# A change to a kernel

A Trainium2 kernel in Tile. Each change is traced through the code before it is run; then its result is given, and at the end why.

## The reference

~~~python
import numpy as np
import jax
import jax.numpy as jnp
def _softmax(x, axis=-1):
    return jax.nn.softmax(x, axis=axis)
def _gelu(x):
    return jax.nn.gelu(x, approximate=True)
def _silu(x):
    return jax.nn.silu(x)
def _sigmoid(x):
    return jax.nn.sigmoid(x)
def _layernorm(x, axis=-1, eps=1e-05):
    m = jnp.mean(x, axis=axis, keepdims=True)
    v = jnp.var(x, axis=axis, keepdims=True)
    return (x - m) / jnp.sqrt(v + eps)
def _scatter_add(tgt, idx, src, axis=0):
    return tgt.at[idx].add(src)
def _segment_sum(src, seg, n):
    return jax.ops.segment_sum(src, seg, n)
kernel_name = 'mk_prb_d1_jaxref_r4_628b53'
def setup_inputs(seed: int=0):
    np.random.seed(seed)
    _w = jnp.asarray
    def _L0_attn_setup():
        import jax, jax.numpy as jnp
        import numpy as np
        import math
        E = 512
        H = 16
        D = E // H
        def _alibi_slopes(n):
            def pow2_slopes(n):
                start = 2 ** (-2 ** (-(math.log2(n) - 3)))
                return [start * start ** i for i in range(n)]
            if math.log2(n).is_integer():
                return pow2_slopes(n)
            c = 2 ** math.floor(math.log2(n))
            return pow2_slopes(c) + _alibi_slopes(2 * c)[::2][:n - c]
        def _alibi_bias(seq_len):
            slopes = jnp.asarray(_alibi_slopes(H), dtype=jnp.float32)
            pos = jnp.arange(seq_len)
            rel = jnp.abs(pos[None, :] - pos[:, None]).astype(jnp.float32)
            return -slopes[:, None, None] * rel[None, :, :]
        key = jax.random.key(seed)
        ks = jax.random.split(key, 5)
        B, S = (2, 512)
        scale = 1.0 / math.sqrt(E)
        x = jax.random.normal(ks[0], (B, S, E), dtype=jnp.float32)
        Wq = jax.random.normal(ks[1], (E, E), dtype=jnp.float32) * scale
        Wk = jax.random.normal(ks[2], (E, E), dtype=jnp.float32) * scale
        Wv = jax.random.normal(ks[3], (E, E), dtype=jnp.float32) * scale
        Wo = jax.random.normal(ks[4], (E, E), dtype=jnp.float32) * scale
        z = jnp.zeros((E,), dtype=jnp.float32)
        return {'x': x, 'Wq': Wq, 'bq': z, 'Wk': Wk, 'bk': z, 'Wv': Wv, 'bv': z, 'Wo': Wo, 'bo': z}
    _L0_attn_in = _L0_attn_setup()
    def _L0_ffn_setup():
        import jax, jax.numpy as jnp
        import numpy as np
        TOP_K = 2
        key = jax.random.key(seed)
        k1, k2, k3, k4 = jax.random.split(key, 4)
        B, S, H, I, E = (2, 256, 512, 352, 8)
        hidden_states = jax.random.normal(k1, (B, S, H), dtype=jnp.float32)
        gate_w = jax.random.normal(k2, (E, H), dtype=jnp.float32) * (1.0 / np.sqrt(H))
        w1 = jax.random.normal(k3, (E, 2 * I, H), dtype=jnp.float32) * (1.0 / np.sqrt(H))
        w2 = jax.random.normal(k4, (E, H, I), dtype=jnp.float32) * (1.0 / np.sqrt(I))
        return {'hidden_states': hidden_states, 'gate_w': gate_w, 'w1': w1, 'w2': w2}
    _L0_ffn_in = _L0_ffn_setup()
    _d = {'L0_attn_x': _L0_attn_in['x'], 'L0_attn_Wq': _L0_attn_in['Wq'], 'L0_attn_bq': _L0_attn_in['bq'], 'L0_attn_Wk': _L0_attn_in['Wk'], 'L0_attn_bk': _L0_attn_in['bk'], 'L0_attn_Wv': _L0_attn_in['Wv'], 'L0_attn_bv': _L0_attn_in['bv'], 'L0_attn_Wo': _L0_attn_in['Wo'], 'L0_attn_bo': _L0_attn_in['bo'], 'L0_ffn_gate_w': _L0_ffn_in['gate_w'], 'L0_ffn_w1': _L0_ffn_in['w1'], 'L0_ffn_w2': _L0_ffn_in['w2']}
    _x0 = _d['L0_attn_x']
    _d['L0_attn_x'] = jax.random.normal(jax.random.fold_in(jax.random.key(seed), 1), (4, 1024, 512), dtype=_x0.dtype)
    del _x0
    return _d
def reference(L0_attn_x, L0_attn_Wq, L0_attn_bq, L0_attn_Wk, L0_attn_bk, L0_attn_Wv, L0_attn_bv, L0_attn_Wo, L0_attn_bo, L0_ffn_gate_w, L0_ffn_w1, L0_ffn_w2):
    def _L0_attn_ref(x, Wq, bq, Wk, bk, Wv, bv, Wo, bo):
        import jax, jax.numpy as jnp
        import numpy as np
        import math
        E = 512
        H = 16
        D = E // H
        def _alibi_slopes(n):
            def pow2_slopes(n):
                start = 2 ** (-2 ** (-(math.log2(n) - 3)))
                return [start * start ** i for i in range(n)]
            if math.log2(n).is_integer():
                return pow2_slopes(n)
            c = 2 ** math.floor(math.log2(n))
            return pow2_slopes(c) + _alibi_slopes(2 * c)[::2][:n - c]
        def _alibi_bias(seq_len):
            slopes = jnp.asarray(_alibi_slopes(H), dtype=jnp.float32)
            pos = jnp.arange(seq_len)
            rel = jnp.abs(pos[None, :] - pos[:, None]).astype(jnp.float32)
            return -slopes[:, None, None] * rel[None, :, :]
        B, S, _ = x.shape
        def proj(W, b):
            return (x @ W.T + b).reshape(B, S, H, D).transpose(0, 2, 1, 3)
        q = proj(Wq, bq)
        k = proj(Wk, bk)
        v = proj(Wv, bv)
        scores = jnp.einsum('bhqd,bhkd->bhqk', q, k) / math.sqrt(D)
        causal = jnp.triu(jnp.ones((S, S), dtype=bool), k=1)
        scores = jnp.where(causal[None, None], -jnp.inf, scores)
        scores = scores + _alibi_bias(S)[None]
        probs = jax.nn.softmax(scores, axis=-1)
        out = jnp.einsum('bhqk,bhkd->bhqd', probs, v)
        out = out.transpose(0, 2, 1, 3).reshape(B, S, E)
        return out @ Wo.T + bo
    def _L0_ffn_ref(hidden_states, gate_w, w1, w2):
        import jax, jax.numpy as jnp
        import numpy as np
        TOP_K = 2
        B, S, H = hidden_states.shape
        E = gate_w.shape[0]
        T = B * S
        x = hidden_states.reshape(T, H)
        logits = jnp.einsum('th,eh->te', x, gate_w)
        probs = jax.nn.softmax(logits, axis=-1)
        topw, sel = jax.lax.top_k(probs, TOP_K)
        topw = topw / jnp.sum(topw, axis=-1, keepdims=True)
        combine = jnp.zeros((T, E), dtype=x.dtype).at[jnp.arange(T)[:, None], sel].add(topw)
        gate_up = jnp.einsum('th,eoh->eto', x, w1)
        g, u = jnp.split(gate_up, 2, axis=-1)
        act = jax.nn.silu(g) * u
        expert_out = jnp.einsum('eti,ehi->eth', act, w2)
        out = jnp.einsum('eth,te->th', expert_out, combine)
        return out.reshape(B, S, H)
    x = L0_attn_x
    xn = _layernorm(x, axis=-1)
    x = x + _L0_attn_ref(xn, L0_attn_Wq, L0_attn_bq, L0_attn_Wk, L0_attn_bk, L0_attn_Wv, L0_attn_bv, L0_attn_Wo, L0_attn_bo) + _L0_ffn_ref(xn, L0_ffn_gate_w, L0_ffn_w1, L0_ffn_w2)
    return x
_drawn_inputs = setup_inputs
def setup_inputs(seed=0):
    import zlib
    import numpy as np
    out = dict(_drawn_inputs(seed))
    spreads = {'L0_attn_bq': (0.0, 0.389),
     'L0_attn_bk': (0.0, 0.8),
     'L0_attn_bv': (0.0, 0.1),
     'L0_attn_bo': (0.0, 0.1)}
    factors = {}
    for name, (base, spread) in spreads.items():
        noise = np.random.default_rng([zlib.crc32(name.encode()), seed]).standard_normal(out[name].shape)
        drawn = base * np.exp(spread * noise) if base else spread * noise
        out[name] = jnp.asarray(drawn.astype(out[name].dtype))
    for name, factor in factors.items():
        out[name] = (out[name] * factor).astype(out[name].dtype)
    return out
~~~

## The kernel

This version passes the check below. Lines that stand in the diff are not repeated here, as marked.

~~~python
import math
from contextlib import ExitStack
import concourse.bass as bass
import concourse.tile as tile
from concourse import mybir
# ... lines 6 to 11 stand in the diff
PSUM = bass.MemoryType.PSUM
P = 128
EPS = 1e-5
MASKED = 1e30
HUGE = 3e38
def alibi_slopes(n):
    start = 2 ** (-(2 ** (-(math.log2(n) - 3))))
    return [start * start**i for i in range(n)]
@with_exitstack
def kernel_body(
    ctx: ExitStack,
    tc: tile.TileContext,
    x: bass.AP,
    wqT: bass.AP,
    bq: bass.AP,
    wkT: bass.AP,
    bk: bass.AP,
    wvT: bass.AP,
    bv: bass.AP,
    woT: bass.AP,
    bo: bass.AP,
    gateT: bass.AP,
    w1T: bass.AP,
    w2T: bass.AP,
    out: bass.AP,
    B: int,
):
    nc = tc.nc
    T, E = x.shape
    S = T // B
    H = 16
    D = E // H
    HC = P // D
# ... lines 45 to 67 stand in the diff
    nc.scalar.dma_start(gate_sb, gateT.rearrange("(c p) n -> p c n", p=P))
    bq_sb = const.tile([P, NC], F32, tag="bq", name="bq_sb")
    bk_sb = const.tile([P, NC], F32, tag="bk", name="bk_sb")
    nc.scalar.dma_start(bq_sb, bq.rearrange("(c p) -> p c", p=P))
    nc.scalar.dma_start(bk_sb, bk.rearrange("(c p) -> p c", p=P))
    bv_sb = const.tile([P, E], F32, tag="bv", name="bv_sb")
    bo_sb = const.tile([P, E], F32, tag="bo", name="bo_sb")
    nc.scalar.dma_start(bv_sb, bv.partition_broadcast(P))
    nc.scalar.dma_start(bo_sb, bo.partition_broadcast(P))
    qscale = const.tile([P, NC], F32, tag="qscale", name="qscale")
    for h in range(H):
        p0 = (h % HC) * D
        nc.gpsimd.memset(
            qscale[p0 : p0 + D, h // HC : h // HC + 1], -1.0 / (math.sqrt(D) * slopes[h])
        )
    logits = const.tile([P, NT, NE], F32, tag="logits", name="logits")
    with tc.tile_pool(name="ln", bufs=3) as ln, tc.tile_pool(
# ... lines 85 to 119 stand in the diff
        for t in range(NT):
            nc.vector.max(top[:, t, :], logits[:, t, :])
            nc.vector.max_index(idx[:, t, :], top[:, t, :], logits[:, t, :])
        idf = ln.tile([P, NT, 2], F32, tag="idf", name="idf", bufs=1)
        nc.vector.tensor_copy(idf, idx[:, :, 0:2])
        iota = ln.tile([P, NE], F32, tag="iota", name="iota", bufs=1)
        nc.gpsimd.iota(
            iota, pattern=[[1, NE]], base=0, channel_multiplier=0, allow_small_or_imprecise_dtypes=True
        )
        ex = ln.tile([P, NT, 1], F32, tag="ex", name="ex", bufs=1)
        share = ln.tile([P, NT, 2], F32, tag="share", name="share", bufs=1)
        nc.vector.tensor_tensor(ex, top[:, :, 1:2], top[:, :, 0:1], ALU.subtract)
        nc.scalar.activation(ex, ex, AF.Exp)
        nc.vector.tensor_scalar(share[:, :, 0:1], ex, 1.0, None, ALU.add)
        nc.vector.reciprocal(share[:, :, 0:1], share[:, :, 0:1])
        nc.vector.tensor_tensor(share[:, :, 1:2], share[:, :, 0:1], ex, ALU.mult)
        pick = ln.tile([P, NT, NE], F32, tag="pick", name="pick", bufs=1)
        for j, dst in enumerate((comb, pick)):
            nc.vector.tensor_tensor(
                dst,
                iota.unsqueeze(1).to_broadcast([P, NT, NE]),
                idf[:, :, j : j + 1].to_broadcast([P, NT, NE]),
                ALU.is_equal,
            )
            nc.vector.tensor_tensor(
                dst, dst, share[:, :, j : j + 1].to_broadcast([P, NT, NE]), ALU.mult
            )
# ... lines 147 to 157 stand in the diff
            pattern=[[-1, S]],
            base=S - P,
            channel_multiplier=1,
            allow_small_or_imprecise_dtypes=True,
        )
        nc.gpsimd.affine_select(
            out=rel,
            in_=rel,
            compare_op=ALU.is_ge,
            fill=MASKED,
            base=S - P,
# ... lines 169 to 359 stand in the diff
                y = ps_y.tile([P, E], F32, tag="y", name=f"ye_{e}_{t}")
                for f, (_, m) in enumerate(FCH):
                    nc.tensor.matmul(
                        y,
                        lhsT=act[:m, f, n * P : (n + 1) * P],
                        rhs=w2[:m, f, :],
                        start=(f == 0),
# ... lines 367 to 376 stand in the diff
            w2 = we.tile([P, NF, E], F32, tag="w2", name=f"w2_{e}")
            nc.sync.dma_start(w1, w1T[e].rearrange("(c p) f -> p c f", p=P))
# ... lines 379 to 385 stand in the diff
                    pu = ps_u.tile([P, TB], F32, tag="u", name=f"pu_{e}_{tb}_{f}")
                    for ps, w0 in ((pg, f0), (pu, FI + f0)):
                        for c in range(NC):
# ... lines 389 to 395 stand in the diff
                    sg = mo.tile([P, TB], F32, tag="sg", name=f"sg_{e}_{tb}_{f}", bufs=3)
                    nc.scalar.activation(sg[:m, :], pg[:m, :], AF.Silu)
                    nc.vector.tensor_tensor(act[:m, f, :], sg[:m, :], pu[:m, :], ALU.mult)
                if pending is not None:
                    down(*pending)
                pending = (e, tb, act, w2)
        down(*pending)
def kernel(**inputs):
    import numpy as _np
    import concourse.bacc as _bacc
    import concourse.tile as _tile
    from concourse import mybir as _mybir
    from concourse.bass_utils import run_bass_kernel_spmd as _run
    x = _np.asarray(inputs["L0_attn_x"])
    B, S, E = x.shape
    def turned(name):
        a = _np.asarray(inputs[name])
        return _np.ascontiguousarray(_np.swapaxes(a, -1, -2))
    laid = {
        "x": _np.ascontiguousarray(x.reshape(B * S, E)),
        "wqT": turned("L0_attn_Wq"),
        "bq": _np.ascontiguousarray(inputs["L0_attn_bq"]),
        "wkT": turned("L0_attn_Wk"),
        "bk": _np.ascontiguousarray(inputs["L0_attn_bk"]),
        "wvT": turned("L0_attn_Wv"),
        "bv": _np.ascontiguousarray(inputs["L0_attn_bv"]),
        "woT": turned("L0_attn_Wo"),
        "bo": _np.ascontiguousarray(inputs["L0_attn_bo"]),
        "gateT": turned("L0_ffn_gate_w"),
        "w1T": turned("L0_ffn_w1"),
        "w2T": turned("L0_ffn_w2"),
    }
    nc = _bacc.Bacc("TRN2", target_bir_lowering=False, num_devices=1)
    arrays, args = {}, []
    for name, a in laid.items():
        arrays[f"in_{name}"] = a
        args.append(
            nc.dram_tensor(f"in_{name}", a.shape, _mybir.dt.from_np(a.dtype), kind="ExternalInput").ap()
        )
    args.append(nc.dram_tensor("out_0", (B * S, E), F32, kind="ExternalOutput").ap())
    with _tile.TileContext(nc) as tc:
        kernel_body(tc, *args, B=B)
    r = _run(nc, [arrays], core_ids=[0])
    return r.results[0]["out_0"].reshape(B, S, E)
~~~

## The check

Each version is built for the chip and then run in the instruction-level simulator with its race detector on. The run must end, and the outputs must be finite and agree with the reference within bounds. A version can fail by a data race, a semaphore race, a deadlock, NaN or inf, wrong values, a read of memory that it has not written, or a refusal by the build. The simulator fills memory that was never written with NaN and refuses most reads of bytes that still belong to an earlier tile. Tile gives a tile its slot at its first write; tiles of one tag take their slots in the order in which the code first writes them, while other ready work may be reordered; a deadlock over slots is found when the kernel is built.

## Change 1, to the kernel above

~~~diff
--- before.py
+++ after.py
@@ -6,6 +6,7 @@
 from concourse.masks import make_identity
 from concourse._compat import with_exitstack
 F32 = mybir.dt.float32
+BF16 = mybir.dt.bfloat16
 U32 = mybir.dt.uint32
 AF = mybir.ActivationFunctionType
 ALU = mybir.AluOpType
@@ -45,23 +46,27 @@
     NC = E // P
     NT = T // P
     ST = S // P
+    QB = 512
+    NQ = S // QB
+    QT = QB // P
     NE = gateT.shape[1]
     FI = w2T.shape[1]
     slopes = alibi_slopes(H)
     const = ctx.enter_context(tc.tile_pool(name="const", bufs=1))
-    acc = const.tile([P, NT, E], F32, tag="acc", name="acc")
-    xnT = const.tile([P, NC, T], F32, tag="xnT", name="xnT")
+    dram = ctx.enter_context(tc.tile_pool(name="dram", bufs=1, space=bass.MemoryType.DRAM))
+    xn_d = [
+        dram.tile([P, NC, LGT * P], F32, name=f"xn_d{g}")
+        for LGT in (4,)
+        for g in range(NT // LGT)
+    ]
+    acc_d = [dram.tile([P, E], F32, name=f"acc_d{t}") for t in range(NT)]
     comb = const.tile([P, NT, NE], F32, tag="comb", name="comb")
     ident = const.tile([P, P], F32, tag="ident", name="ident")
+    identb = const.tile([P, P], BF16, tag="identb", name="identb")
     LG = 4
     x_t = x.rearrange("(g n p) e -> g p n e", p=P, n=LG)
-    for g in range(NT // LG):
-        for n in range(LG) if g == 0 else [None]:
-            src, dst = x_t[g], acc[:, g * LG : (g + 1) * LG, :]
-            if n is not None:
-                src, dst = src[:, n, :], dst[:, n, :]
-            nc.sync.dma_start(dst, src)
     make_identity(nc, ident)
+    nc.vector.tensor_copy(identb, ident)
     eps = const.tile([P, 1], F32, tag="eps", name="eps")
     nc.gpsimd.memset(eps, EPS)
     gate_sb = const.tile([P, NC, NE], F32, tag="gate", name="gate_sb")
@@ -85,35 +90,42 @@
         name="ln_ps", bufs=3, space=PSUM
     ) as ln_ps, tc.tile_pool(name="lg_ps", bufs=2, space=PSUM) as lg_ps:
         for g in range(NT // LG):
+            xg = ln.tile([P, LG, E], F32, tag="xg", name=f"xg{g}")
+            for n in range(LG) if g == 0 else [None]:
+                s_, d_ = x_t[g], xg
+                if n is not None:
+                    s_, d_ = s_[:, n, :], d_[:, n, :]
+                nc.sync.dma_start(d_, s_)
             mv = ln.tile([P, LG, 2], F32, tag="mv", name=f"mv{g}")
             for n in range(LG):
                 t = g * LG + n
                 stats = ln.tile([P, 6], F32, tag="stats", name=f"stats{t}")
-                nc.vector.bn_stats(stats, acc[:, t, :])
+                nc.vector.bn_stats(stats, xg[:, n, :])
                 nc.vector.bn_aggr(mv[:, n, :], stats)
             rstd = ln.tile([P, LG, 1], F32, tag="rstd", name=f"rstd{g}")
             nc.scalar.activation(rstd, mv[:, :, 1:2], AF.Sqrt, bias=eps)
             nc.vector.reciprocal(rstd, rstd)
             plg = lg_ps.tile([P, LG, NE], F32, tag="plg", name=f"plg{g}")
+            xnT = ln.tile([P, NC, LG * P], F32, tag="xnT", name=f"xnT{g}")
             for n in range(LG):
                 t = g * LG + n
                 xn = ln.tile([P, E], F32, tag="xn", name=f"xn{t}")
                 nc.vector.tensor_scalar(
-                    xn, acc[:, t, :], mv[:, n, 0:1], rstd[:, n, :], ALU.subtract, ALU.mult
-                )
-                nc.gpsimd.tensor_tensor(acc[:, t, :], acc[:, t, :], bo_sb, ALU.add)
+                    xn, xg[:, n, :], mv[:, n, 0:1], rstd[:, n, :], ALU.subtract, ALU.mult
+                )
                 ptr = ln_ps.tile([P, NC, P], F32, tag="ptr", name=f"ptr{t}")
                 for c in range(NC):
                     nc.tensor.transpose(ptr[:, c, :], xn[:, c * P : (c + 1) * P], ident)
-                nc.scalar.copy(xnT[:, :, t * P : (t + 1) * P], ptr)
+                nc.scalar.copy(xnT[:, :, n * P : (n + 1) * P], ptr)
                 for c in range(NC):
                     nc.tensor.matmul(
                         plg[:, n, :],
-                        lhsT=xnT[:, c, t * P : (t + 1) * P],
+                        lhsT=xnT[:, c, n * P : (n + 1) * P],
                         rhs=gate_sb[:, c, :],
                         start=(c == 0),
                         stop=(c == NC - 1),
                     )
+            nc.gpsimd.dma_start(xn_d[g], xnT)
             nc.vector.tensor_copy(logits[:, g * LG : (g + 1) * LG, :], plg)
         top = ln.tile([P, NT, 8], F32, tag="top", name="top", bufs=1)
         idx = ln.tile([P, NT, 8], U32, tag="idx", name="idx", bufs=1)
@@ -147,11 +159,10 @@
         nc.vector.tensor_tensor(comb, comb, pick, ALU.add)
     with ExitStack() as actx:
         wp = actx.enter_context(tc.tile_pool(name="wp", bufs=1))
-        qkv = actx.enter_context(tc.tile_pool(name="qkv", bufs=2))
-        sp = actx.enter_context(tc.tile_pool(name="sp", bufs=3))
-        ps_s = actx.enter_context(tc.tile_pool(name="ps_s", bufs=2, space=PSUM))
-        ps_t = actx.enter_context(tc.tile_pool(name="ps_t", bufs=2, space=PSUM))
-        ps_m = actx.enter_context(tc.tile_pool(name="ps_m", bufs=2, space=PSUM))
+        qkv = actx.enter_context(tc.tile_pool(name="qkv", bufs=1))
+        sp = actx.enter_context(tc.tile_pool(name="sp", bufs=2))
+        ps_s = actx.enter_context(tc.tile_pool(name="ps_s", bufs=6, space=PSUM))
+        ps_o = actx.enter_context(tc.tile_pool(name="ps_o", bufs=1, space=PSUM))
         rel = wp.tile([P, S], F32, tag="rel", name="rel")
         nc.gpsimd.iota(
             rel,
@@ -169,191 +180,322 @@
             pattern=[[-1, S]],
             channel_multiplier=1,
         )
-        weights = {}
-        def load_weights(c):
+        NK = ST
+        place = wp.tile([P, NK], F32, tag="place", name="place")
+        nc.gpsimd.iota(
+            place,
+            pattern=[[P, NK]],
+            base=-(S - QB),
+            channel_multiplier=1,
+            allow_small_or_imprecise_dtypes=True,
+        )
+        kbias = wp.tile([P, H, NK], F32, tag="kbias", name="kbias")
+        for h in range(H):
+            nc.gpsimd.tensor_scalar(kbias[:, h, :], place, slopes[h], None, ALU.mult)
+        qplace = wp.tile([P, QT, HC], F32, tag="qplace", name="qplace")
+        nc.gpsimd.iota(
+            qplace,
+            pattern=[[P, QT], [0, HC]],
+            base=0,
+            channel_multiplier=1,
+            allow_small_or_imprecise_dtypes=True,
+        )
+        quarter = wp.tile([P, P], BF16, tag="quarter", name="quarter")
+        nc.gpsimd.memset(quarter, 1.0)
+        ones_b = wp.tile([P, P], BF16, tag="ones_b", name="ones_b")
+        nc.gpsimd.memset(ones_b, 1.0)
+        for h in range(HC):
+            r = slice(h * D, (h + 1) * D)
+            for base, sign in ((3 * D, 1), (-3 * D + D - 1, -1)):
+                nc.gpsimd.affine_select(
+                    out=quarter[r],
+                    in_=quarter[r],
+                    compare_op=ALU.is_ge,
+                    fill=0.0,
+                    base=base,
+                    pattern=[[sign, P]],
+                    channel_multiplier=-sign * D,
+                )
+            nc.gpsimd.memset(quarter[h * D : h * D + 3, :], 0.0)
+        ones_f = wp.tile([P, D], F32, tag="ones_f", name="ones_f")
+        nc.gpsimd.memset(ones_f, 1.0)
+        terms = []
+        for k in range(2):
+            t3 = wp.tile([P, QT, HC, D], BF16, tag=f"terms{k}", name=f"terms{k}")
+            nc.gpsimd.memset(t3, 0.0)
+            for r in range(1, P // D):
+                nc.gpsimd.memset(t3[: r * D, :, :, 3 + r : 4 + r], MASKED)
+            terms.append(t3)
+        wv_sb = wp.tile([P, NC, E], F32, tag="wv", name="wv_sb")
+        wo_sb = wp.tile([P, NC, E], F32, tag="wo", name="wo_sb")
+        nc.sync.dma_start(wv_sb, wvT.rearrange("(i p) o -> p i o", p=P))
+        nc.sync.dma_start(wo_sb, woT.rearrange("(i p) o -> p i o", p=P))
+        units = [(b, c) for b in range(B) for c in range(NC)]
+        xnT, qs, ks, vs, oTs, mTs = {}, {}, {}, {}, {}, {}
+        def load_x(b):
+            for s in range(NQ):
+                t = qkv.tile([P, NC, QB], F32, tag="xnT", name=f"xnT_{b}_{s}", bufs=3)
+                nc.sync.dma_start(t, xn_d[b * NQ + s])
+                xnT[b, s] = t
+        def qk_pieces(b, c):
             cols = slice(c * P, (c + 1) * P)
-            ws = []
-            for name, w in (("wq", wqT), ("wk", wkT), ("wv", wvT)):
-                t = wp.tile([P, NC, P], F32, tag=name, name=f"{name}{c}")
+            if c == 0:
+                load_x(b)
+            ws = {}
+            for name, w in (("q", wqT), ("k", wkT)):
+                t = wp.tile([P, NC, P], F32, tag=f"w{name}", name=f"w{name}_{b}_{c}", bufs=2)
                 nc.sync.dma_start(t, w[:, cols].rearrange("(i p) o -> p i o", p=P))
-                ws.append(t)
-            wo = wp.tile([P, E], F32, tag="wo", name=f"wo{c}", bufs=2)
-            nc.sync.dma_start(wo, woT[cols, :])
-            weights[c] = (*ws, wo)
-        groups = [(c, b) for c in range(NC) for b in range(B)]
-        heads = {}
-        def project(c, b):
-            if b == 0:
-                load_weights(c)
-            wq, wk, wv, _ = weights[c]
-            qT = qkv.tile([P, S], F32, tag="qT", name=f"qT_{c}_{b}")
-            kT = qkv.tile([P, S], F32, tag="kT", name=f"kT_{c}_{b}")
-            v = qkv.tile([P, ST, HC, D + 1], F32, tag="v", name=f"v_{c}_{b}")
-            nc.gpsimd.memset(v[:, :, :, D : D + 1], 1.0)
-            heads[c, b] = (qT, kT, v)
-            def qk_piece(which, w, dst, s0, n):
-                ps = ps_m.tile([P, 512], F32, tag="m", name=f"p{which}_{c}_{b}_{s0}")
+                ws[name] = t
+            def piece(which, s):
+                ps = ps_s.tile([P, QB], F32, tag="s", name=f"p{which}_{b}_{c}_{s}")
                 for i in range(NC):
                     nc.tensor.matmul(
-                        ps[:, :n],
-                        lhsT=w[:, i, :],
-                        rhs=xnT[:, i, b * S + s0 : b * S + s0 + n],
+                        ps,
+                        lhsT=ws[which][:, i, :],
+                        rhs=xnT[b, s][:, i, :],
                         start=(i == 0),
                         stop=(i == NC - 1),
                     )
+                dst = qkv.tile([P, QB], F32, tag=which, name=f"{which}_{b}_{c}_{s}", bufs=5)
                 if which == "q":
                     nc.vector.tensor_scalar(
-                        dst[:, s0 : s0 + n],
-                        ps[:, :n],
-                        bq_sb[:, c : c + 1],
-                        qscale[:, c : c + 1],
-                        ALU.add,
-                        ALU.mult,
-                    )
+                        dst, ps, bq_sb[:, c : c + 1], qscale[:, c : c + 1], ALU.add, ALU.mult
+                    )
+                    qs[b, c, s] = dst
                 else:
-                    nc.scalar.activation(
-                        dst[:, s0 : s0 + n], ps[:, :n], AF.Identity, bias=bk_sb[:, c : c + 1]
-                    )
-            def v_piece(t0, n):
-                ps = ps_m.tile([P, 4, P], F32, tag="m", name=f"pv_{c}_{b}_{t0}")
-                for t in range(n):
-                    tok = b * S + (t0 + t) * P
-                    for i in range(NC):
-                        nc.tensor.matmul(
-                            ps[:, t, :],
-                            lhsT=xnT[:, i, tok : tok + P],
-                            rhs=wv[:, i, :],
-                            start=(i == 0),
-                            stop=(i == NC - 1),
-                        )
-                for t in range(n):
-                    nc.vector.tensor_tensor(
-                        v[:, t0 + t, :, 0:D],
-                        ps[:, t, :].rearrange("p (h d) -> p h d", d=D),
-                        bv_sb[:, c * P : (c + 1) * P].rearrange("p (h d) -> p h d", d=D),
-                        ALU.add,
-                    )
-            for s0 in range(0, S, 512):
-                n = min(512, S - s0)
-                yield lambda s0=s0, n=n: qk_piece("q", wq, qT, s0, n)
-                yield lambda s0=s0, n=n: qk_piece("k", wk, kT, s0, n)
-            for t0 in range(0, ST, 4):
-                yield lambda t0=t0: v_piece(t0, min(4, ST - t0))
-        n_evacuated = 0
-        def evacuate(dst, src):
-            nonlocal n_evacuated
-            n_evacuated += 1
-            if n_evacuated % 2:
-                nc.scalar.copy(dst, src)
-            else:
-                nc.vector.tensor_copy(dst, src)
-        probs, sums = {}, {}
-        def scores(u):
-            c, b, i, h = u
-            qT, kT, _ = heads[c, b]
+                    nc.scalar.activation(dst, ps, AF.Identity, bias=bk_sb[:, c : c + 1])
+                    ks[b, c, s] = dst
+            return [lambda w=w, s=s: piece(w, s) for s in range(NQ) for w in "qk"]
+        def v_pieces(b):
+            def piece(t):
+                ps = ps_s.tile([P, E], F32, tag="s", name=f"pv_{b}_{t}")
+                for i in range(NC):
+                    nc.tensor.matmul(
+                        ps,
+                        lhsT=xnT[b, t // QT][:, i, (t % QT) * P : (t % QT + 1) * P],
+                        rhs=wv_sb[:, i, :],
+                        start=(i == 0),
+                        stop=(i == NC - 1),
+                    )
+                v = qkv.tile([P, E], F32, tag="v", name=f"v_{b}_{t}", bufs=12)
+                nc.vector.tensor_tensor(v, ps, bv_sb, ALU.add)
+                vs[b, t] = v
+            return [lambda t=t: piece(t) for t in range(ST)]
+        def out_pieces(b):
+            def piece(i):
+                t = b * ST + i
+                xr = sp.tile([P, E], F32, tag="xr", name=f"xr{t}")
+                nc.sync.dma_start(xr, x[t * P : (t + 1) * P, :])
+                nc.gpsimd.tensor_tensor(xr, xr, bo_sb, ALU.add)
+                y = ps_s.tile([P, E], F32, tag="s", name=f"y{t}")
+                for c in range(NC):
+                    nc.tensor.matmul(
+                        y,
+                        lhsT=oTs[b, c, i // QT][:, (i % QT) * P : (i % QT + 1) * P],
+                        rhs=wo_sb[:, c, :],
+                        start=(c == 0),
+                        stop=(c == NC - 1),
+                    )
+                nc.vector.tensor_tensor(xr, y, xr, ALU.add)
+                nc.sync.dma_start(acc_d[t], xr)
+            return [lambda i=i: piece(i) for i in range(ST)]
+        M_GROUPS = [
+            (s, i, k0)
+            for s in range(NQ)
+            for i in range(s * QT, (s + 1) * QT)
+            for k0 in range(0, (i + 1) * P, QB)
+        ]
+        S_GROUPS = [(s, j) for s in range(NQ) for j in range((s + 1) * QT)]
+        leasts = {}
+        def largest(b, c, g):
+            s, i, k0 = M_GROUPS[g]
             L = (i + 1) * P
-            r = slice(h * D, (h + 1) * D)
-            ps = ps_s.tile([P, S], F32, tag="s", name=f"s_{c}_{b}_{i}_{h}")
-            for k0 in range(0, L, 512):
-                k1 = min(L, k0 + 512)
+            n = min(QB, L - k0)
+            pss = []
+            for h in range(HC):
+                r = slice(h * D, (h + 1) * D)
+                ps = ps_s.tile([P, QB], F32, tag="s", name=f"m_{b}_{c}_{g}_{h}")
                 nc.tensor.matmul(
-                    ps[:, k0:k1],
-                    lhsT=qT[r, i * P : (i + 1) * P],
-                    rhs=kT[r, k0:k1],
+                    ps[:, :n],
+                    lhsT=qs[b, c, s][r, (i % QT) * P : (i % QT + 1) * P],
+                    rhs=ks[b, c, k0 // QB][r, :n],
                     start=True,
                     stop=True,
                 )
-            slope = slopes[c * HC + h]
-            pr = sp.tile([P, S], F32, tag="pr", name=f"pr_{c}_{b}_{i}_{h}")
-            least = sp.tile([P, 1], F32, tag="least", name=f"least_{c}_{b}_{i}_{h}", bufs=4)
-            nc.vector.tensor_tensor_reduce(
-                out=pr[:, :L],
-                in0=ps[:, :L],
-                in1=rel[:, S - L :],
-                scale=slope,
-                scalar=HUGE,
-                op0=ALU.add,
-                op1=ALU.min,
-                accum_out=least,
-            )
-            nc.scalar.activation(pr[:, :L], pr[:, :L], AF.Exp, bias=least, scale=-1.0)
-            probs[u] = pr
-        def values(u):
-            c, b, i, h = u
-            v = heads[c, b][2]
-            pr = probs.pop(u)
-            if h == 0:
-                sums[c, b, i] = ps_m.tile([P, HC, D + 1], F32, tag="m", name=f"o_{c}_{b}_{i}")
-            o = sums[c, b, i]
-            for j0 in range(0, i + 1, 4):
-                n = min(4, i + 1 - j0)
-                pt = ps_t.tile([P, 4, P], F32, tag="t", name=f"pt_{c}_{b}_{i}_{h}_{j0}")
-                for j in range(n):
-                    nc.tensor.transpose(
-                        pt[:, j, :], pr[:, (j0 + j) * P : (j0 + j + 1) * P], ident
-                    )
-                prT = sp.tile([P, 4, P], F32, tag="prT", name=f"prT_{c}_{b}_{i}_{h}_{j0}", bufs=4)
-                evacuate(prT[:, :n, :], pt[:, :n, :])
-                for j in range(n):
-                    nc.tensor.matmul(
-                        o[:, h, :],
-                        lhsT=prT[:, j, :],
-                        rhs=v[:, j0 + j, h, :],
-                        start=(j0 + j == 0),
-                        stop=(j0 + j == i),
-                    )
-        def output(c, b, i):
-            o = sums.pop((c, b, i))
-            inv = sp.tile([P, HC, 1], F32, tag="inv", name=f"inv_{c}_{b}_{i}", bufs=2)
-            nc.vector.reciprocal(inv, o[:, :, D : D + 1])
-            on = sp.tile([P, P], F32, tag="on", name=f"on_{c}_{b}_{i}", bufs=2)
-            nc.vector.tensor_tensor(
-                on.rearrange("p (h d) -> p h d", d=D),
-                o[:, :, 0:D],
-                inv.to_broadcast([P, HC, D]),
-                ALU.mult,
-            )
-            pt = ps_m.tile([P, P], F32, tag="m", name=f"pot_{c}_{b}_{i}")
-            nc.tensor.transpose(pt, on, ident)
-            oT = sp.tile([P, P], F32, tag="oT", name=f"oT_{c}_{b}_{i}", bufs=2)
-            nc.scalar.copy(oT, pt)
-            y = ps_m.tile([P, E], F32, tag="m", name=f"y_{c}_{b}_{i}")
-            nc.tensor.matmul(y, lhsT=oT, rhs=weights[c][3], start=True, stop=True)
-            t = b * ST + i
-            nc.vector.tensor_tensor(acc[:, t, :], y, acc[:, t, :], ALU.add)
-        for piece in project(*groups[0]):
+                pss.append(ps)
+            if k0 == 0 and i % QT == 0:
+                leasts[s] = sp.tile([P, NQ, QT, HC], F32, tag="least", name=f"l_{b}_{c}_{s}")
+            lt = leasts[s]
+            for h in range(HC):
+                junk = sp.tile([P, QB], BF16, tag="junk", name=f"junk_{b}_{c}_{g}_{h}")
+                nc.vector.tensor_tensor_reduce(
+                    out=junk[:, :n],
+                    in0=pss[h][:, :n],
+                    in1=rel[:, S - L + k0 : S - L + k0 + n],
+                    scale=1.0,
+                    scalar=HUGE if k0 == 0 else lt[:, k0 // QB - 1, i % QT, h : h + 1],
+                    op0=ALU.add,
+                    op1=ALU.min,
+                    accum_out=lt[:, k0 // QB, i % QT, h : h + 1],
+                )
+            if i % QT == QT - 1 and k0 + n == L:
+                finish_largest(b, c, s)
+        def finish_largest(b, c, s):
+            lt = leasts.pop(s)[:, s]
+            t3 = terms[s % 2]
+            f = sp.tile([P, QT, HC], F32, tag="f", name=f"f_{b}_{c}_{s}")
+            nc.vector.tensor_tensor(f, qplace, lt, ALU.subtract)
+            for k in range(3):
+                nc.vector.tensor_copy(t3[:, :, :, k], f)
+                if k < 2:
+                    nc.vector.tensor_tensor(f, f, t3[:, :, :, k], ALU.subtract)
+            pt = ps_s.tile([P, QT, P], BF16, tag="s", name=f"pt_{b}_{c}_{s}")
+            for i in range(QT):
+                nc.tensor.transpose(
+                    pt[:, i, :], t3[:, i].rearrange("p h d -> p (h d)"), identb
+                )
+            mT = sp.tile([P, QT, P], BF16, tag="mT", name=f"mT_{b}_{c}_{s}", bufs=3)
+            nc.vector.tensor_copy(mT, pt)
+            mTs[b, c, s] = mT.rearrange("p i q -> p (i q)")
+        probs = {}
+        def scores(b, c, g):
+            s, j = S_GROUPS[g]
+            q0 = max(j * P - s * QB, 0)
+            n = QB - q0
+            pss = []
+            for h in range(HC):
+                r = slice(h * D, (h + 1) * D)
+                ps = ps_s.tile([P, QB], F32, tag="s", name=f"s_{b}_{c}_{g}_{h}")
+                nc.tensor.matmul(
+                    ps[:, :n],
+                    lhsT=ks[b, c, j // QT][r, (j % QT) * P : (j % QT + 1) * P],
+                    rhs=qs[b, c, s][r, q0:],
+                    start=True,
+                    stop=False,
+                )
+                pss.append(ps)
+            diagonal = j * P >= s * QB
+            for h in range(HC):
+                if diagonal:
+                    nc.tensor.matmul(
+                        pss[h][:, :P],
+                        lhsT=quarter[h * D : h * D + 7, :],
+                        rhs=mTs[b, c, s][h * D : h * D + 7, q0 : q0 + P],
+                        start=False,
+                        stop=False,
+                    )
+            for h in range(HC):
+                nc.tensor.matmul(
+                    pss[h][:, :n],
+                    lhsT=ones_b[h * D : h * D + 3, :],
+                    rhs=mTs[b, c, s][h * D : h * D + 3, q0:],
+                    start=False,
+                    stop=True,
+                )
+            prs = []
+            for h in range(HC):
+                hh = c * HC + h
+                pr = sp.tile([P, QB], F32, tag="pr", name=f"pr_{b}_{c}_{g}_{h}", bufs=10)
+                d = j + (NK - QT) - s * QT
+                nc.scalar.activation(
+                    pr[:, :n],
+                    pss[h][:, :n],
+                    AF.Exp,
+                    bias=kbias[:, hh, d : d + 1],
+                    scale=-slopes[hh],
+                )
+                if diagonal:
+                    nc.gpsimd.affine_select(
+                        out=pr[:, :P],
+                        in_=pr[:, :P],
+                        compare_op=ALU.is_ge,
+                        fill=0.0,
+                        base=0,
+                        pattern=[[1, P]],
+                        channel_multiplier=-1,
+                    )
+                prs.append(pr)
+            probs[b, c, g] = prs
+        def values(b, c, g):
+            s, j = S_GROUPS[g]
+            q0 = max(j * P - s * QB, 0)
+            n = QB - q0
+            prs = probs.pop((b, c, g))
+            if j == 0:
+                oTs[b, c, s] = (
+                    ps_o.tile([P, QB], F32, tag="o", name=f"o_{b}_{c}_{s}"),
+                    ps_o.tile([P, QB], F32, tag="sum", name=f"sum_{b}_{c}_{s}"),
+                )
+            o, sm = oTs[b, c, s]
+            last = j == (s + 1) * QT - 1
+            for dst in (o, sm):
+                for h in range(HC):
+                    col = c * P + h * D
+                    nc.tensor.matmul(
+                        dst[h * D : (h + 1) * D, q0:],
+                        lhsT=vs[b, j][:, col : col + D] if dst is o else ones_f,
+                        rhs=prs[h][:, :n],
+                        start=(j == 0),
+                        stop=last,
+                        skip_group_check=True,
+                    )
+            if last:
+                inv = sp.tile([P, QB], F32, tag="inv", name=f"inv_{b}_{c}_{s}")
+                nc.vector.reciprocal(inv, sm)
+                oT = sp.tile([P, QB], F32, tag="oT", name=f"oT_{b}_{c}_{s}", bufs=10)
+                nc.vector.tensor_tensor(oT, o, inv, ALU.mult)
+                oTs[b, c, s] = oT
+        for piece in qk_pieces(*units[0]) + v_pieces(0)[:QT]:
             piece()
-        waiting, ended = [], []
-        def advance(keep):
-            while len(waiting) > keep:
-                u = waiting.pop(0)
-                values(u)
-                if ended:
-                    output(*ended.pop(0))
-                if u[3] == HC - 1:
-                    ended.append(u[:3])
-        for n, (c, b) in enumerate(groups):
-            pieces = list(project(*groups[n + 1])) if n + 1 < len(groups) else []
-            for i in range(ST):
-                for h in range(HC):
-                    scores((c, b, i, h))
-                    waiting.append((c, b, i, h))
-                    advance(2)
-                    if h == 1 and pieces:
-                        pieces.pop(0)()
-            for piece in pieces:
-                piece()
-        advance(0)
-        for done in ended:
-            output(*done)
+        late_v = v_pieces(0)[QT:]
+        NG = len(S_GROUPS)
+        assert NG == len(M_GROUPS)
+        todo = qk_pieces(*units[1])
+        for g in range(NG):
+            largest(*units[0], g)
+            if g % 3 == 0 and todo:
+                todo.pop(0)()
+        for piece in todo:
+            piece()
+        behind = None
+        out_todo = []
+        for n, (b, c) in enumerate(units):
+            todo = late_v + out_todo
+            late_v, out_todo = [], []
+            if n + 2 < len(units):
+                todo += qk_pieces(*units[n + 2])
+            if c == NC - 1 and b + 1 < B:
+                vp = v_pieces(b + 1)
+                todo += vp[:QT]
+                late_v = vp[QT:]
+            for g in range(NG):
+                scores(b, c, g)
+                if behind is not None:
+                    values(*behind)
+                behind = (b, c, g)
+                if n + 1 < len(units):
+                    largest(*units[n + 1], g)
+                take = -(-len(todo) // (NG - g))
+                for _ in range(take):
+                    todo.pop(0)()
+            if c == NC - 1:
+                values(*behind)
+                behind = None
+                out_todo = out_pieces(b)
+        for piece in out_todo:
+            piece()
     FCH = [(f, min(P, FI - f)) for f in range(0, FI, P)]
     NF = len(FCH)
     TB = 512
-    with tc.tile_pool(name="we", bufs=2) as we, tc.tile_pool(name="mo", bufs=2) as mo, tc.tile_pool(
-        name="ps_g", bufs=2, space=PSUM
-    ) as ps_g, tc.tile_pool(name="ps_u", bufs=2, space=PSUM) as ps_u, tc.tile_pool(
-        name="ps_y", bufs=4, space=PSUM
-    ) as ps_y:
+    with tc.tile_pool(name="big", bufs=1) as big, tc.tile_pool(name="we", bufs=2) as we, tc.tile_pool(
+        name="mo", bufs=2
+    ) as mo, tc.tile_pool(name="ps_g", bufs=2, space=PSUM) as ps_g, tc.tile_pool(
+        name="ps_u", bufs=2, space=PSUM
+    ) as ps_u, tc.tile_pool(name="ps_y", bufs=4, space=PSUM) as ps_y:
+        accs = [big.tile([P, E], F32, tag=f"acc{t}", name=f"acc{t}") for t in range(NT)]
+        xts = [
+            big.tile([P, NC, TB], F32, tag=f"xt{tb}", name=f"xt{tb}") for tb in range(T // TB)
+        ]
         def down(e, tb, act, w2):
             for n in range(TB // P):
                 t = tb * (TB // P) + n
@@ -367,10 +509,10 @@
                         stop=(f == NF - 1),
                     )
                 nc.vector.scalar_tensor_tensor(
-                    acc[:, t, :], y, comb[:, t, e : e + 1], acc[:, t, :], ALU.mult, ALU.add
+                    accs[t], y, comb[:, t, e : e + 1], accs[t], ALU.mult, ALU.add
                 )
                 if e == NE - 1:
-                    nc.sync.dma_start(out[t * P : (t + 1) * P, :], acc[:, t, :])
+                    nc.sync.dma_start(out[t * P : (t + 1) * P, :], accs[t])
         pending = None
         for e in range(NE):
             w1 = we.tile([P, NC, 2 * FI], F32, tag="w1", name=f"w1_{e}")
@@ -379,7 +521,11 @@
             for f, (f0, m) in enumerate(FCH):
                 nc.sync.dma_start(w2[:m, f, :], w2T[e, f0 : f0 + m, :])
             for tb in range(T // TB):
-                toks = slice(tb * TB, (tb + 1) * TB)
+                if e == 0:
+                    nc.sync.dma_start(xts[tb], xn_d[tb])
+                    for n in range(TB // P):
+                        t = tb * (TB // P) + n
+                        nc.scalar.dma_start(accs[t], acc_d[t])
                 act = mo.tile([P, NF, TB], F32, tag="act", name=f"act_{e}_{tb}")
                 for f, (f0, m) in enumerate(FCH):
                     pg = ps_g.tile([P, TB], F32, tag="g", name=f"pg_{e}_{tb}_{f}")
@@ -389,7 +535,7 @@
                             nc.tensor.matmul(
                                 ps[:m, :],
                                 lhsT=w1[:, c, w0 : w0 + m],
-                                rhs=xnT[:, c, toks],
+                                rhs=xts[tb][:, c, :],
                                 start=(c == 0),
                                 stop=(c == NC - 1),
                             )
~~~

### Trace

1. The hunks in order.
- BF16 is added.
- `acc` and the resident `xnT` leave `const`. DRAM tiles `xn_d` (8) and `acc_d` (32) arrive, with `identb`.
- LayerNorm: tags `xg` and `xnT` (bufs 3), and one DMA per group to `xn_d[g]`.
- Attention pools: `qkv`, `sp`, `ps_s` (6 banks), `ps_o` (tags `o`, `sum`).
- Constants: `place`, `kbias`, `qplace`, `quarter`, `ones_b`, `ones_f`, `terms0/1`.
- New pieces: q/k, v, out, `largest`, `finish_largest`, `scores` (keys on partitions), `values`, and a new driver loop.
- MoE: `accs` and `xts` are loaded from DRAM.

2. Sizes: S=1024, NQ=2, QT=4, NT=32, NC=4, HC=4, D=32, NK=8.
- PSUM: 6 + 1 + 1 = 8 banks in attention, 3 + 2 in LayerNorm, 2 + 2 + 4 in MoE.
- SBUF in attention: const about 7 KiB, wp about 32, qkv 24 + 20 + 24 = 68, sp about 54, so about 160 KiB.
- MoE: 64 + 64 + 22 + 12 + 12 + 6 + 7 = about 187 KiB. The Trainium skill's SBUF page gives about 208 usable, so both fit.

3. LayerNorm. `xnT[:, :, n * P : (n + 1) * P]` is written for n=0..3 before `nc.gpsimd.dma_start(xn_d[g], xnT)`. Group g holds tokens 512g..512g+511. The reader asks for `xn_d[b * NQ + s]`; b=3, s=1 gives 7, the last group. The MoE reads `xn_d[tb]` with TB=512, the same blocks. These DRAM buffers are pool tiles, so dependencies are tracked. Each has its own `name`, which points to separate tags; how the default is derived inside a comprehension is not printed. This stays a small risk.

4. Group counts. S_GROUPS: 4 + 8 = 12. M_GROUPS: s=0 gives 4; s=1 has i=4..7 with L=640..1024, two k0 each, 8. The assert holds.

5. `largest`. For s=1, k0=0 writes `lt[:, 0, ...]` from HUGE, and k0=512 takes `lt[:, k0 // QB - 1, ...]` as start and writes index 1. `finish_largest` reads `[:, s]`: index 0 for s=0, 1 for s=1, both fully written. The rel slice at key k gives i*P + p - k. The start value is now a [P,1] fp32 operand; pointer scalars are legal for VectorE, though whether this builder argument takes one is unseen. `junk` is bf16 but `accum_out` is fp32, and any rounding of the minimum cancels in the softmax quotient.

6. Arithmetic in `scores`. ps = -s/slope; rows 0..2 of mT add f = qplace - least in three bf16 parts; exp scale is -slope. kbias is slope*(128d - 512 + p), d = j + 4 - 4s. For s=0, j=0, d=4 gives p; s=1, j=0 gives p-512; s=1, j=7 gives 384+p. The exponent is s - slope*(q-k) + slope*least, logit minus maximum.

7. Can the exponent overflow for future keys? `quarter` row 3+r is one on columns 32r..32r+31, rows 0..2 are zero, and `t3[: r * D, :, :, 3 + r : 4 + r]` is 1e30 for queries below 32r. A key in a later quarter gets +1e30, exp 0. Inside one quarter the excess is at most 31*0.707 = 22 plus a score of several units, finite. `affine_select` keeps query x >= key p, zeroing the rest. This relies on the partition counter of a sliced `affine_select` starting at the slice; the `base=3 * D` form is consistent with that.

8. Are the mT rows initialised? `t3` is memset to 0, columns 0..2 copied, columns 4..6 masked; "p h d -> p (h d)" puts head h at partition 32h. Row slices of 7 and 3 start at 0/32/64/96, legal row tiles. bf16 transposes write a bf16 PSUM tile in aligned even runs and are read by VectorE. Mixed fp32 and bf16 matmuls all add fp32 into one group; the group opens over `:n` and closes over `:n`. Each head has its own bank, so no two row tiles share a bank without a reader between them.

9. `values`. Four heads write partitions 32h..32h+31 of one bank with `start=(j == 0)`. By the PSUM page a first matmul clears bits only in the quadrants it writes, so head 1 does not erase head 0. At j=0, q0=0 and all 512 columns are written; j=7 of s=1 writes 384..511. lhsT is [128,32], a column tile at 96 for h=3. `o` and `sum` have one slot each; the next s starts after reciprocal and multiply, issued earlier.

10. Slots of q and k (5 each). Is there a cycle? In unit n=1, todo has 4 entries, so q0,k0,q1,k1 pop at g=0..3. q(3,1) is the sixth q tile and needs q(1,0), last read by scores g=3. k(3,1), popped at g=3, needs k(1,0), last read at g=7. Both wait on instructions later in code. The blocked q piece holds one `s` bank while scores g=3 takes 4; 5 of 6. The blocked k piece leaves 5 for scores g=4..7, which need 4 and are freed by Exp. Those Exp instructions share ScalarE with the blocked k evacuation, but are ready and may be scheduled ahead of it. Nothing in scores 4..7 needs unit 3's k, so no cycle closes, given that reordering.

11. Other rings. mT (3): unit n's two plus (n+1,0) at g=3; (n+1,1) at g=11 takes (n,0)'s slot, free after g=3. pr (10): two groups, 8. v (12): 8 + 4 in n=3; the late four in n=4 follow all reads of v(0,·), since `values(*behind)` ran; v(b,4) is needed at g=8 and is written by g=3 at latest. xnT (3): `load_x(1)` is called at n=2, after the last b=0 q/k/v pieces. w (2): unit n+2's load follows unit n's pieces. oT (10): 8, plus (1,0,0) and (1,0,1); (1,1,0) comes in n=5 after out pieces end in n=4.

12. Output. `oTs` is a tuple until last, then the SBUF tile; out pieces run after c=3's final values. `acc_d[t]` gets x + bo + attention; `accs[t]` is loaded at e=0 before `down(0, tb)`. All 32 are written once.

13. Weighing. Slots, banks, masks and indices all close. Riskiest is the sixth k tile written at g=3 against a read at g=7, closed by ready work being free to pass it; next are the default DRAM tags and the pointer start value. No printed line leads to a failure; the forecast is a pass.

Verdict before the run: it passes the check (chance of passing: 75 in 100).

### Result

The version passed the check. It also gave the right result on a Trainium2 chip.

## Why change 1 passed

A near version produced NaN or inf:

~~~text
NonfiniteError: dt.float32@s_0_0_0_0_1171_set:[[512, 128], [1, 512]]_acted has 10 nonfinite elements, 0.0152587890625%
~~~

From that version to this one:

~~~diff
--- before.py
+++ after.py
@@ -201,6 +201,21 @@
             allow_small_or_imprecise_dtypes=True,
         )
+        quarter = wp.tile([P, P], BF16, tag="quarter", name="quarter")
+        nc.gpsimd.memset(quarter, 1.0)
         ones_b = wp.tile([P, P], BF16, tag="ones_b", name="ones_b")
         nc.gpsimd.memset(ones_b, 1.0)
+        for h in range(HC):
+            r = slice(h * D, (h + 1) * D)
+            for base, sign in ((3 * D, 1), (-3 * D + D - 1, -1)):
+                nc.gpsimd.affine_select(
+                    out=quarter[r],
+                    in_=quarter[r],
+                    compare_op=ALU.is_ge,
+                    fill=0.0,
+                    base=base,
+                    pattern=[[sign, P]],
+                    channel_multiplier=-sign * D,
+                )
+            nc.gpsimd.memset(quarter[h * D : h * D + 3, :], 0.0)
         ones_f = wp.tile([P, D], F32, tag="ones_f", name="ones_f")
         nc.gpsimd.memset(ones_f, 1.0)
@@ -209,4 +224,6 @@
             t3 = wp.tile([P, QT, HC, D], BF16, tag=f"terms{k}", name=f"terms{k}")
             nc.gpsimd.memset(t3, 0.0)
+            for r in range(1, P // D):
+                nc.gpsimd.memset(t3[: r * D, :, :, 3 + r : 4 + r], MASKED)
             terms.append(t3)
         wv_sb = wp.tile([P, NC, E], F32, tag="wv", name="wv_sb")
@@ -358,4 +375,14 @@
                 )
                 pss.append(ps)
+            diagonal = j * P >= s * QB
+            for h in range(HC):
+                if diagonal:
+                    nc.tensor.matmul(
+                        pss[h][:, :P],
+                        lhsT=quarter[h * D : h * D + 7, :],
+                        rhs=mTs[b, c, s][h * D : h * D + 7, q0 : q0 + P],
+                        start=False,
+                        stop=False,
+                    )
             for h in range(HC):
                 nc.tensor.matmul(
@@ -378,5 +405,5 @@
                     scale=-slopes[hh],
                 )
-                if j * P >= s * QB:
+                if diagonal:
                     nc.gpsimd.affine_select(
                         out=pr[:, :P],
~~~

The risky access is the Exp on a diagonal block, taken before `affine_select` zeroes future keys. Rows 0..2 subtract only the maximum over causal keys, so a future key keeps `slope*(k - q)` plus a score difference. For head 0 the slope is 2^-0.5 = 0.7071, and a gap of 127 gives 89.8, past the fp32 exp limit of about 88.7.

The near version stops there. The message names `s_0_0_0_0` with suffix `_acted`: batch 0, unit 0, group 0, head 0, a diagonal block. Its 10 nonfinite elements out of 128 x 512 = 65536 are 0.01526%, likely the far corner of future keys. The later `fill=0.0` would have overwritten them, but the simulator rejects the nonfinite activation output itself.

This version adds the `quarter` matmul with `start=False`. Row 3+r of `quarter` is one on key columns 32r..32r+31, and `t3[: r * D, :, :, 3 + r : 4 + r]` holds 1e30 for queries below 32r. Scale `-slopes[hh]` turns that into exp of a huge negative number, 0. Within one quarter the gap is at most 31, adding at most 21.9. The message sets the finiteness rule; the arithmetic comes from the code.

The trace in hindsight. The forecast was right. Step 7 decided it: it asked whether future keys overflow and closed it with the masked rows.

Step 10's "q(3,1) is the sixth q tile" is false: six q tiles exist for units 0 to 2, so it is the eighth, reusing the slot of the third, `q(1,0)`. Step 13's "sixth k tile" is likewise the eighth. The dependencies named still hold.

The pass settles one guess: the [P,1] `scalar` operand (step 5). It does not settle the partition counter of the sliced `affine_select` (step 7), and step 7 overstates how much the result relies on it. With a counter that did not restart at the slice, `quarter` would be zero for heads 1 to 3 of each chunk. The steepest slope among those is 0.5, so a gap of 127 adds 63.5, which leaves room below 88.7, and the later `fill=0.0` still zeroes the future keys. Head 0, whose slope needs the mask, has a slice that starts at partition 0 either way. It also confirms that the slot rings in steps 10 and 11 build.

To carry over. When a softmax applies its causal mask after Exp, compute the largest exponent over the masked elements too, from the steepest slope and the widest gap in a diagonal block, because the simulator rejects nonfinite activation output even if a later instruction would zero it.
